# A change to a kernel

A Trainium2 kernel in Tile for eight cores. Each change is traced through the code before it is run; then its result is given, and at the end why.

## The inputs

From the reference program:

~~~python
kernel_name = 'mk_sandwich_d1_jaxref_r4_0dc602'
_drawn_inputs = setup_float32
def setup_float32(seed: int=0):
    np.random.seed(seed)
    _w = jnp.asarray
    def _L0_attn_setup():
        import jax, jax.numpy as jnp
        import numpy as np
        D_MODEL = 256
        NUM_HEADS = 16
        D_K = D_MODEL // NUM_HEADS
        B, S = (4, 512)
        key = jax.random.key(0)
        k1, k2, k3 = jax.random.split(key, 3)
        x = jax.random.normal(k1, (B, S, D_MODEL), dtype=jnp.float32)
        w_qkv = jax.random.normal(k2, (3, NUM_HEADS, D_K, D_MODEL), dtype=jnp.float32) / np.sqrt(D_MODEL)
        w_o = jax.random.normal(k3, (D_MODEL, D_MODEL), dtype=jnp.float32) / np.sqrt(D_MODEL)
        return {'x': x, 'w_qkv': w_qkv, 'w_o': w_o}
    _L0_attn_in = _L0_attn_setup()
    def _L0_ffn_setup():
        import jax, jax.numpy as jnp
        import numpy as np
        D_MODEL, D_FF, RANK = (256, 1024, 64)
        B, S = (4, 1024)
        key = jax.random.key(0)
        ks = jax.random.split(key, 7)
        return {'x': jax.random.normal(ks[0], (B, S, D_MODEL), dtype=jnp.float32), 'U1': jax.random.normal(ks[1], (D_MODEL, RANK), dtype=jnp.float32) * 0.02, 'V1': jax.random.normal(ks[2], (RANK, D_FF), dtype=jnp.float32) * 0.02, 'b1': jnp.zeros((D_FF,), dtype=jnp.float32), 'U2': jax.random.normal(ks[3], (D_FF, RANK), dtype=jnp.float32) * 0.02, 'V2': jax.random.normal(ks[4], (RANK, D_MODEL), dtype=jnp.float32) * 0.02, 'b2': jnp.zeros((D_MODEL,), dtype=jnp.float32)}
    _L0_ffn_in = _L0_ffn_setup()
    _d = {'L0_attn_x': _L0_attn_in['x'], 'L0_attn_w_qkv': _L0_attn_in['w_qkv'], 'L0_attn_w_o': _L0_attn_in['w_o'], 'L0_ffn_U1': _L0_ffn_in['U1'], 'L0_ffn_V1': _L0_ffn_in['V1'], 'L0_ffn_b1': _L0_ffn_in['b1'], 'L0_ffn_U2': _L0_ffn_in['U2'], 'L0_ffn_V2': _L0_ffn_in['V2'], 'L0_ffn_b2': _L0_ffn_in['b2']}
    _x0 = _d['L0_attn_x']
    _d['L0_attn_x'] = jax.random.normal(jax.random.fold_in(jax.random.key(0), 1), (8, 1024, 256), dtype=_x0.dtype)
    del _x0
    return _d
def setup_float32(seed=0):
    import zlib
    import numpy as np
    out = dict(_drawn_inputs(seed))
    spreads = {'L0_ffn_b1': (0.0, 0.1), 'L0_ffn_b2': (0.0, 0.1)}
    factors = {'L0_ffn_U1': 3.59, 'L0_ffn_V1': 3.605}
    for name, (base, spread) in spreads.items():
        noise = np.random.default_rng([zlib.crc32(name.encode()), seed]).standard_normal(out[name].shape)
        drawn = base * np.exp(spread * noise) if base else spread * noise
        out[name] = jnp.asarray(drawn.astype(out[name].dtype))
    for name, factor in factors.items():
        out[name] = (out[name] * factor).astype(out[name].dtype)
    return out
def setup_inputs():
    return {k: jnp.asarray(v).astype(jnp.bfloat16) for k, v in setup_float32(0).items()}
~~~

## The kernel

This version passes the check below.

~~~python
from concourse import mybir
import concourse.bass as bass
from concourse.masks import make_identity
FP = mybir.dt.float32
BF = mybir.dt.bfloat16
AF = mybir.ActivationFunctionType
ALU = mybir.AluOpType
EPS = 1e-5
NCH = 4
CW = 256
def input_shard_spec():
    return {"L0_attn_x": (("core_a", "core_b", "hbm"), None, None)}
def kernel(tc, ins, outs):
    nc = tc.nc
    out = outs[0]
    x_d = ins["L0_attn_x"][0].rearrange("(c t p) m -> c p t m", c=NCH, p=128)
    wqkv_d = ins["L0_attn_w_qkv"].rearrange("q h k m -> (q h k) m").rearrange("(r p) m -> p r m", p=128)
    with tc.sbuf_pool(name="const", bufs=1) as cp, \
         tc.sbuf_pool(name="work", bufs=2) as wp, \
         tc.sbuf_pool(name="ptp", bufs=8) as ptp, \
         tc.psum_pool(name="scp", bufs=3) as scp, \
         tc.psum_pool(name="avp", bufs=1) as avp, \
         tc.psum_pool(name="msp", bufs=1) as msp:
        msb = msp.tile([128, 2, 256], FP, name="msb")
        msn = [0]
        def ms(dt=FP):
            msn[0] += 1
            h = msb[:, msn[0] % 2, :]
            return h if dt == FP else h.bitcast(dt).rearrange("p (a b) -> p a b", a=2)
        xs = [cp.tile([128, 2, 256], BF, name=f"x{c}") for c in range(NCH)]
        wq_sb = cp.tile([128, 6, 256], BF, name="wq_sb")
        wo_sb = cp.tile([128, 2, 256], BF, name="wo_sb")
        u1 = cp.tile([128, 2, 64], BF, name="u1")
        v1 = cp.tile([65, 1024], BF, name="v1")
        u2 = cp.tile([128, 8, 64], BF, name="u2")
        v2 = cp.tile([65, 256], BF, name="v2")
        nc.sync.dma_start(out=xs[0][:], in_=x_d[0])
        nc.scalar.dma_start(out=wq_sb[:], in_=wqkv_d)
        for c in range(1, NCH):
            nc.sync.dma_start(out=xs[c][:], in_=x_d[c])
        nc.sync.dma_start(out=wo_sb[:], in_=ins["L0_attn_w_o"].rearrange("(r p) d -> p r d", p=128))
        nc.sync.dma_start(out=u1[:], in_=ins["L0_ffn_U1"].rearrange("(c p) r -> p c r", p=128))
        nc.sync.dma_start(out=v1[0:64, :], in_=ins["L0_ffn_V1"][:, :])
        nc.sync.dma_start(out=v1[64:65, :], in_=ins["L0_ffn_b1"][:].unsqueeze(0))
        nc.sync.dma_start(out=u2[:], in_=ins["L0_ffn_U2"].rearrange("(c p) r -> p c r", p=128))
        nc.sync.dma_start(out=v2[0:64, :], in_=ins["L0_ffn_V2"][:, :])
        nc.sync.dma_start(out=v2[64:65, :], in_=ins["L0_ffn_b2"][:].unsqueeze(0))
        warm = cp.tile([128, 512], BF, name="warm")
        nc.vector.memset(warm[:], 0.0)
        ident = cp.tile([128, 128], BF, name="ident")
        make_identity(nc, ident[:])
        nhalf = cp.tile([128, 2], FP, name="nhalf")
        nc.gpsimd.memset(nhalf[:], -0.5)
        par = cp.tile([128, 2], FP, name="par")
        wT = cp.tile([128, 3, 2, 256], BF, name="wT")
        woT = cp.tile([128, 2, 256], BF, name="woT")
        va = cp.tile([128, 8, 16, 17], BF, name="va")
        xT = [cp.tile([128, 2, CW], BF, name=f"xT{c}") for c in range(NCH)]
        qs = [cp.tile([128, 2, CW], BF, name=f"qs{c}") for c in range(NCH)]
        qp2 = [cp.tile([128, 2, 8, CW], BF, name=f"qp{c}") for c in range(2)]
        qp = [qp2[c % 2] for c in range(NCH)]
        kT = [cp.tile([128, 2, CW], BF, name=f"kT{c}") for c in range(NCH)]
        x1 = [cp.tile([128, 2, 256], FP, name=f"x1_{c}") for c in range(NCH)]
        nmr = [cp.tile([128, 2], FP, name=f"nmr{c}") for c in range(NCH)]
        res = [cp.tile([128, 2, 256], BF, name=f"res{c}") for c in range(NCH)]
        pT1 = [cp.tile([65, CW], BF, name=f"pT1_{c}") for c in range(NCH)]
        qf = [cp.tile([65, CW], BF, name=f"qf_{c}") for c in range(NCH)]
        every = [cp.tile([128, 8, 512], BF, name=f"ev{c}") for c in range(NCH)]
        nc.vector.memset(qp[0][:], 0.0)
        nc.gpsimd.memset(va[:, :, :, 16:17], 1.0)
        nc.gpsimd.memset(qp[1][:], 0.0)
        for c in range(NCH):
            nc.gpsimd.memset(pT1[c][64:65, :], 1.0)
            nc.gpsimd.memset(qf[c][64:65, :], 1.0)
        def stats(src, tag):
            st = wp.tile([128, 2, 6], FP, name="st" + tag)
            mv = wp.tile([128, 2, 2], FP, name="mv" + tag)
            ve = wp.tile([128, 2], FP, name="ve" + tag)
            rs = wp.tile([128, 2], FP, name="rs" + tag)
            for t in range(2):
                nc.vector.bn_stats(st[:, t, :], src[t])
            for t in range(2):
                nc.vector.bn_aggr(mv[:, t, :], st[:, t, :])
            nc.vector.tensor_scalar(ve[:], mv[:, :, 1], EPS, None, op0=ALU.add)
            nc.gpsimd.tensor_tensor(rs[:], ve[:], nhalf[:], op=ALU.pow)
            return mv, rs
        def ln_T(src, dst, tag):
            mv, rs = stats(src, tag)
            yield 2
            xn = wp.tile([128, 2, 256], BF, name="xn" + tag)
            for t in range(2):
                nc.vector.tensor_scalar(xn[:, t, :], src[t], mv[:, t, 0:1], rs[:, t:t + 1],
                                        op0=ALU.subtract, op1=ALU.mult)
            yield 1
            ps = ms(BF)
            for mc in range(2):
                for t in range(2):
                    nc.tensor.transpose(ps[:, mc, t * 128:(t + 1) * 128], xn[:, t, mc * 128:(mc + 1) * 128], ident[:])
            nc.vector.tensor_copy(dst[:], ps)
            yield 2
        def wtrans(i):
            ps = scp.tile([128, 2, 1024], BF, name="sc")
            for r in range(2):
                for mc in range(2):
                    nc.tensor.transpose(ps[:, 0, mc * 256 + r * 128:mc * 256 + r * 128 + 128],
                                        wq_sb[:, 2 * i + r, mc * 128:(mc + 1) * 128], ident[:])
            dst = wT[:, i, :, :].rearrange("p c d -> p (c d)")
            if i == 1:
                nc.scalar.copy(dst, ps[:, 0, 0:512])
            else:
                nc.vector.tensor_copy(dst, ps[:, 0, 0:512])
        def pad(c):
            for s in range(4):
                for b in range(2):
                    nc.vector.tensor_scalar(qp[c][32 * s:32 * s + 32, :, 2 * s + b, :], qs[c][32 * s:32 * s + 32, :, :],
                                            par[32 * s:32 * s + 32, b:b + 1], None, op0=ALU.mult)
                if s % 2 == 1:
                    yield 1
        def prep(c):
            yield from ln_T([xs[c][:, t, :] for t in range(2)], xT[c], "a")
            big = scp.tile([128, 4, CW], FP, name="sc") if c == 0 else None
            for qk, dst in ((0, qs[c]), (1, kT[c])):
                for T in range(2):
                    ps = big[:, qk * 2 + T, :] if c == 0 else ms()
                    for mc in range(2):
                        nc.tensor.matmul(ps, lhsT=wT[:, qk, mc, T * 128:(T + 1) * 128],
                                         rhs=xT[c][:, mc, :], start=(mc == 0), stop=(mc == 1))
                    if c == 0 and qk == 1:
                        nc.scalar.copy(dst[:, T, :], ps)
                    else:
                        nc.vector.tensor_copy(dst[:, T, :], ps)
                    yield 1
                if qk == 0:
                    yield from pad(c)
            for t in range(2):
                ps = ms()
                for mc in range(2):
                    nc.tensor.matmul(ps, lhsT=xT[c][:, mc, t * 128:(t + 1) * 128], rhs=wT[:, 2, mc, :],
                                     start=(mc == 0), stop=(mc == 1))
                nc.vector.tensor_copy(va[:, 2 * c + t, :, 0:16], ps.rearrange("p (h d) -> p h d", d=16))
                yield 1
        def wo_prep():
            for r in range(2):
                ps = ms(BF)[:, :, 0:128]
                for dc in range(2):
                    nc.tensor.transpose(ps[:, dc, :], wo_sb[:, r, dc * 128:(dc + 1) * 128], ident[:])
                nc.vector.tensor_copy(woT[:, :, r * 128:(r + 1) * 128], ps)
                yield 1
        units = []
        for c in range(NCH):
            for T in range(2):
                units.append((c, T, None, 2 * c + 1))
                for kb in [2 * c] + list(range(2 * c)):
                    for hf in range(2):
                        units.append((c, T, hf, kb))
        N = len(units)
        first_of = {}
        for n, (c, T, hf, kb) in enumerate(units):
            first_of.setdefault((c, T), n)
        last_of = {(c, T): n for n, (c, T, hf, kb) in enumerate(units)}
        st_sc, st_pt, st_av, st_at = {}, {}, {}, {}
        def S(n):
            c, T, hf, kb = units[n]
            sc = scp.tile([128, 1024], FP, name="sc")
            st_sc[n] = sc
            kk = kT[kb // 2][:, T, (kb % 2) * 128:(kb % 2) * 128 + 128]
            for b in range(2):
                rhs = qp[c][:, T, 4 * b:4 * b + 4, 128:] if hf is None else qp[c][:, T, 4 * hf + 2 * b:4 * hf + 2 * b + 2, :]
                nc.tensor.matmul(sc[:, b * 512:(b + 1) * 512], lhsT=kk, rhs=rhs, start=True, stop=True)
        def E(n):
            c, T, hf, kb = units[n]
            sc = st_sc.pop(n)
            pt = ptp.tile([128, 1024], BF, name="pt")
            st_pt[n] = pt
            nc.scalar.activation(pt[:], sc[:], AF.Exp, scale=0.25)
            if kb >= 2 * c:
                v = pt[:].rearrange("p (h q) -> p h q", h=8 if hf is None else 4)[:, :, 0:128]
                nc.gpsimd.affine_select(out=v, in_=v, pattern=[[0, 8 if hf is None else 4], [1, 128]],
                                        base=0, channel_multiplier=-1, compare_op=ALU.is_ge, fill=0.0)
        def A(n):
            c, T, hf, kb = units[n]
            pt = st_pt.pop(n)
            first = n == first_of[c, T]
            last = n == last_of[c, T]
            if first:
                st_av[c, T] = avp.tile([128, 2, 8, 17], FP, name="av")
            av = st_av[c, T]
            heads = range(8) if hf is None else range(4 * hf, 4 * hf + 4)
            for t in ([1] if hf is None else [0, 1]):
                for j, hh in enumerate(heads):
                    blk = pt[:, j * 128:(j + 1) * 128] if hf is None else pt[:, j * 256 + t * 128:j * 256 + t * 128 + 128]
                    nc.tensor.matmul(av[:, t, hh, :], lhsT=blk, rhs=va[:, kb, T * 8 + hh, :],
                                     start=(first and j == 0), stop=last, skip_group_check=True)
            if last:
                if T == 0:
                    st_at[c] = wp.tile([128, 2, 256], BF, name="at")
                rc = wp.tile([128, 2, 8], FP, name="rc")
                nc.vector.reciprocal(rc[:], av[:, :, :, 16])
                nc.vector.tensor_tensor(st_at[c][:, :, T * 128:(T + 1) * 128].rearrange("p t (h d) -> p t h d", d=16), av[:, :, :, 0:16],
                                        rc[:].unsqueeze(3).to_broadcast([128, 2, 8, 16]), op=ALU.mult)
                if T == 1:
                    add(post(c), 2)
        def post(c):
            at = st_at[c]
            aT = wp.tile([128, 2, CW], BF, name="aT")
            ps = ms(BF)
            for dc in range(2):
                for t in range(2):
                    nc.tensor.transpose(ps[:, dc, t * 128:(t + 1) * 128], at[:, t, dc * 128:(dc + 1) * 128], ident[:])
            nc.vector.tensor_copy(aT[:], ps)
            yield 2
            po = []
            for t in range(2):
                ps = ms()
                po.append(ps)
                for dc in range(2):
                    nc.tensor.matmul(ps, lhsT=aT[:, dc, t * 128:(t + 1) * 128], rhs=woT[:, dc, :],
                                     start=(dc == 0), stop=(dc == 1))
            mv, rs = stats(po, "b")
            yield ("hold", 2)
            for t in range(2):
                nc.vector.scalar_tensor_tensor(x1[c][:, t, :], po[t], rs[:, t:t + 1], xs[c][:, t, :], op0=ALU.mult, op1=ALU.add)
            nc.vector.scalar_tensor_tensor(nmr[c][:], mv[:, :, 0], -1.0, rs[:], op0=ALU.mult, op1=ALU.mult)
            yield 1
            hT = wp.tile([128, 2, CW], BF, name="hT")
            yield from ln_T([x1[c][:, t, :] for t in range(2)], hT, "c")
            pp = ms()[0:64, :]
            for mc in range(2):
                nc.tensor.matmul(pp, lhsT=u1[:, mc, :], rhs=hT[:, mc, :], start=(mc == 0), stop=(mc == 1))
            nc.vector.tensor_copy(pT1[c][0:64, :], pp)
            yield 1
        gst = {}
        def ffn_h(c, hf):
            if hf == 0:
                gst[c] = wp.tile([128, 8, CW], BF, name="gs")
            ph = scp.tile([128, 4, CW], FP, name="sc")
            for f in range(4):
                ff = hf * 4 + f
                nc.tensor.matmul(ph[:, f, :], lhsT=v1[:, ff * 128:(ff + 1) * 128], rhs=pT1[c][:], start=True, stop=True)
            nc.scalar.activation(gst[c][:, hf * 4:hf * 4 + 4, :], ph[:], AF.Gelu_apprx_tanh)
        def ffn_o(c):
            gs = gst[c]
            pq = ms()[0:64, :]
            for f in range(8):
                nc.tensor.matmul(pq, lhsT=u2[:, f, :], rhs=gs[:, f, :], start=(f == 0), stop=(f == 7))
            nc.vector.tensor_copy(qf[c][0:64, :], pq)
            yield 2
            pf = []
            for t in range(2):
                ps = ms()
                pf.append(ps)
                nc.tensor.matmul(ps, lhsT=qf[c][:, t * 128:(t + 1) * 128], rhs=v2[:], start=True, stop=True)
            mv, rs = stats(pf, "d")
            yield ("hold", 2)
            cst = wp.tile([128, 2], FP, name="cst")
            nc.vector.tensor_tensor(cst[:], mv[:, :, 0], rs[:], op=ALU.mult)
            nc.vector.tensor_tensor(cst[:], nmr[c][:], cst[:], op=ALU.subtract)
            ft = wp.tile([128, 2, 256], FP, name="ft")
            for t in range(2):
                nc.vector.scalar_tensor_tensor(ft[:, t, :], pf[t], rs[:, t:t + 1], x1[c][:, t, :], op0=ALU.mult, op1=ALU.add)
            for t in range(2):
                nc.vector.tensor_scalar(res[c][:, t, :], ft[:, t, :], cst[:, t:t + 1], None, op0=ALU.add)
            yield 1
        bg = []
        now = [0]
        held = []
        def add(gen, d=0, front=False):
            e = [now[0] + d, gen]
            bg.insert(0, e) if front else bg.append(e)
            return e
        def advance(e):
            try:
                r = next(e[1])
            except StopIteration:
                if e in bg:
                    bg.remove(e)
                return False
            if isinstance(r, tuple):
                held.append(e)
                r = r[1]
            e[0] = now[0] + r
            return True
        def step(force=False):
            if held:
                if force or held[0][0] <= now[0]:
                    advance(held.pop())
                return
            for e in list(bg):
                if force or e[0] <= now[0]:
                    if advance(e):
                        if e in bg:
                            bg.remove(e)
                            bg.append(e)
                        return
        def finish(e):
            while held:
                advance(held.pop())
            while advance(e):
                while held:
                    advance(held.pop())
        with tc.manual_schedule(engines={mybir.EngineType.PE, mybir.EngineType.Activation, mybir.EngineType.DVE}):
            nc.vector.tensor_reduce(par[:], ident[:].rearrange("p (s b d) -> p b s d", b=2, d=16), op=ALU.add, axis=mybir.AxisListType.XY)
            wps = scp.tile([128, 512], FP, name="sc")
            for _ in range(10):
                nc.tensor.matmul(wps[:], lhsT=warm[:, 0:128], rhs=warm[:], start=True, stop=True)
            p0 = [0, prep(0)]
            advance(p0)
            advance(p0)
            for i in range(3):
                wtrans(i)
            finish(p0)
            pe = {1: add(prep(1))}
            step()
            S(0)
            S(1)
            queue = []
            ready_av = 0
            for n in range(N):
                now[0] = n
                if n + 2 < N:
                    if units[n + 2][0] != units[n + 1][0]:
                        finish(pe[units[n + 2][0]])
                    S(n + 2)
                E(n)
                queue.append(n)
                k = 0
                while queue and queue[0] <= n - 2 and k < 2:
                    m = queue[0]
                    if m == first_of[units[m][0], units[m][1]] and n < ready_av:
                        break
                    A(queue.pop(0))
                    k += 1
                    if m == last_of[units[m][0], units[m][1]]:
                        ready_av = n + 2
                c = units[n][0]
                if n == first_of[c, 0] and c + 1 < NCH:
                    if c + 1 not in pe:
                        pe[c + 1] = add(prep(c + 1), 0, True)
                    if c == 0:
                        add(wo_prep(), 8)
                step()
                if c == 0:
                    step()
            while queue:
                A(queue.pop(0))
            tasks = [(cc_, hf) for cc_ in range(NCH - 1) for hf in range(2)]
            for k in range(len(tasks)):
                step(True)
                step(True)
                ffn_h(*tasks[k])
                if tasks[k][1] == 1:
                    add(ffn_o(tasks[k][0]))
            while bg:
                step(True)
            for hf in range(2):
                ffn_h(NCH - 1, hf)
            finish(add(ffn_o(NCH - 1)))
        with tc.collective(replica_groups=[list(range(8))], shared_outs=[e[:] for e in every], sems=4) as cc:
            for c in range(NCH):
                cc.remote_dma_broadcast_einops(every[c][:], res[c][:].rearrange("p t m -> p (t m)"), remote_sem=cc.sems[c], repeat="R p f -> S p R f")
            for c in range(NCH):
                cc.wait_inc(cc.sems[c], 16, acquire=[every[c][:]])
        od = out.rearrange("r (c t p) m -> c p r t m", c=NCH, p=128)
        for c in range(NCH):
            ev = every[c][:].rearrange("p r (t m) -> p r t m", t=2)
            for t in range(2):
                eng = nc.sync if t == 0 else nc.scalar
                eng.dma_start(out=od[c][:, :, t, :], in_=ev[:, :, t, :])
~~~

## The check

Each version is built for the chip and then run in the instruction-level simulator with its race detector on. The run must end, and the outputs must be finite and agree with the reference within bounds. A version can fail by a data race, a semaphore race, a deadlock, NaN or inf, wrong values, a read of memory that it has not written, or a refusal by the build. The simulator fills memory that was never written with NaN and refuses most reads of bytes that still belong to an earlier tile. Tile gives a tile its slot at its first write; tiles of one tag take their slots in the order in which the code first writes them, while other ready work may be reordered; a deadlock over slots is found when the kernel is built. The race detector takes semaphore waits and drains, with what follows from them, as order. Queue order serves between TensorE's matmuls and transposes, except in the row-tile case below; on another engine it does not order a compute instruction's write after an earlier compute instruction's read, whatever the distance. It also counts as data races, when nothing orders them, two engines on one PSUM bank and 32-partition quadrant, reads included; two matmuls from different row tiles of one tiling mode into one bank and quadrant; and two Pool instructions in which different Q7 cores both read or both write the same 16 partitions, the cores being counted from each operand's start partition. A wait on an engine's compute instruction covers its earlier compute instructions. Most reads of SBUF or PSUM bytes last written under another tensor's name are refused, padding included.

## Change 1, to the kernel above

~~~diff
--- before.py
+++ after.py
@@ -21,12 +21,9 @@
          tc.psum_pool(name="scp", bufs=3) as scp, \
          tc.psum_pool(name="avp", bufs=1) as avp, \
          tc.psum_pool(name="msp", bufs=1) as msp:
-        msb = msp.tile([128, 2, 256], FP, name="msb")
-        msn = [0]
         def ms(dt=FP):
-            msn[0] += 1
-            h = msb[:, msn[0] % 2, :]
-            return h if dt == FP else h.bitcast(dt).rearrange("p (a b) -> p a b", a=2)
+            t = msp.tile([128, 512], FP, name="ms")
+            return t[:] if dt == FP else t[:, 0:256].bitcast(dt)
         xs = [cp.tile([128, 2, 256], BF, name=f"x{c}") for c in range(NCH)]
         wq_sb = cp.tile([128, 6, 256], BF, name="wq_sb")
         wo_sb = cp.tile([128, 2, 256], BF, name="wo_sb")
@@ -46,11 +43,8 @@
         nc.sync.dma_start(out=v2[0:64, :], in_=ins["L0_ffn_V2"][:, :])
         nc.sync.dma_start(out=v2[64:65, :], in_=ins["L0_ffn_b2"][:].unsqueeze(0))
         warm = cp.tile([128, 512], BF, name="warm")
-        nc.vector.memset(warm[:], 0.0)
         ident = cp.tile([128, 128], BF, name="ident")
-        make_identity(nc, ident[:])
         nhalf = cp.tile([128, 2], FP, name="nhalf")
-        nc.gpsimd.memset(nhalf[:], -0.5)
         par = cp.tile([128, 2], FP, name="par")
         wT = cp.tile([128, 3, 2, 256], BF, name="wT")
         woT = cp.tile([128, 2, 256], BF, name="woT")
@@ -61,43 +55,42 @@
         qp = [qp2[c % 2] for c in range(NCH)]
         kT = [cp.tile([128, 2, CW], BF, name=f"kT{c}") for c in range(NCH)]
         x1 = [cp.tile([128, 2, 256], FP, name=f"x1_{c}") for c in range(NCH)]
-        nmr = [cp.tile([128, 2], FP, name=f"nmr{c}") for c in range(NCH)]
-        res = [cp.tile([128, 2, 256], BF, name=f"res{c}") for c in range(NCH)]
-        pT1 = [cp.tile([65, CW], BF, name=f"pT1_{c}") for c in range(NCH)]
-        qf = [cp.tile([65, CW], BF, name=f"qf_{c}") for c in range(NCH)]
-        every = [cp.tile([128, 8, 512], BF, name=f"ev{c}") for c in range(NCH)]
-        nc.vector.memset(qp[0][:], 0.0)
-        nc.gpsimd.memset(va[:, :, :, 16:17], 1.0)
-        nc.gpsimd.memset(qp[1][:], 0.0)
-        for c in range(NCH):
-            nc.gpsimd.memset(pT1[c][64:65, :], 1.0)
-            nc.gpsimd.memset(qf[c][64:65, :], 1.0)
+        nmr = [cp.tile([128, 2], FP, name=f"nmr{c}") for c in range(5)]
+        res = [cp.tile([128, 2, 256], BF, name=f"res{c}") for c in range(5)]
+        pT1 = [cp.tile([65, CW], BF, name=f"pT1_{c}") for c in range(5)]
+        qf = [cp.tile([65, CW], BF, name=f"qf_{c}") for c in range(5)]
+        every = [cp.tile([128, 8, 512 if c < 3 else 256], BF, name=f"ev{c}") for c in range(5)]
         def stats(src, tag):
+            k = len(src)
             st = wp.tile([128, 2, 6], FP, name="st" + tag)
             mv = wp.tile([128, 2, 2], FP, name="mv" + tag)
             ve = wp.tile([128, 2], FP, name="ve" + tag)
             rs = wp.tile([128, 2], FP, name="rs" + tag)
-            for t in range(2):
+            for t in range(k):
                 nc.vector.bn_stats(st[:, t, :], src[t])
-            for t in range(2):
+            for t in range(k):
                 nc.vector.bn_aggr(mv[:, t, :], st[:, t, :])
-            nc.vector.tensor_scalar(ve[:], mv[:, :, 1], EPS, None, op0=ALU.add)
-            nc.gpsimd.tensor_tensor(rs[:], ve[:], nhalf[:], op=ALU.pow)
+            nc.vector.tensor_scalar(ve[:, 0:k], mv[:, 0:k, 1], EPS, None, op0=ALU.add)
+            nc.gpsimd.tensor_tensor(rs[:, 0:k], ve[:, 0:k], nhalf[:, 0:k], op=ALU.pow)
             return mv, rs
         def ln_T(src, dst, tag):
+            k = len(src)
             mv, rs = stats(src, tag)
             yield 2
             xn = wp.tile([128, 2, 256], BF, name="xn" + tag)
-            for t in range(2):
+            for t in range(k):
                 nc.vector.tensor_scalar(xn[:, t, :], src[t], mv[:, t, 0:1], rs[:, t:t + 1],
                                         op0=ALU.subtract, op1=ALU.mult)
             yield 1
-            ps = ms(BF)
+            to_T([xn[:, t, :] for t in range(k)], dst)
+            yield 2
+        def to_T(src, dst):
+            k = len(src)
+            ps = ms(BF)[:, 0:256 * k].rearrange("p (a q) -> p a q", a=2)
             for mc in range(2):
-                for t in range(2):
-                    nc.tensor.transpose(ps[:, mc, t * 128:(t + 1) * 128], xn[:, t, mc * 128:(mc + 1) * 128], ident[:])
-            nc.vector.tensor_copy(dst[:], ps)
-            yield 2
+                for t in range(k):
+                    nc.tensor.transpose(ps[:, mc, t * 128:(t + 1) * 128], src[t][:, mc * 128:(mc + 1) * 128], ident[:])
+            nc.vector.tensor_copy(dst, ps)
         def wtrans(i):
             ps = scp.tile([128, 2, 1024], BF, name="sc")
             for r in range(2):
@@ -105,161 +98,163 @@
                     nc.tensor.transpose(ps[:, 0, mc * 256 + r * 128:mc * 256 + r * 128 + 128],
                                         wq_sb[:, 2 * i + r, mc * 128:(mc + 1) * 128], ident[:])
             dst = wT[:, i, :, :].rearrange("p c d -> p (c d)")
-            if i == 1:
-                nc.scalar.copy(dst, ps[:, 0, 0:512])
-            else:
-                nc.vector.tensor_copy(dst, ps[:, 0, 0:512])
-        def pad(c):
-            for s in range(4):
-                for b in range(2):
-                    nc.vector.tensor_scalar(qp[c][32 * s:32 * s + 32, :, 2 * s + b, :], qs[c][32 * s:32 * s + 32, :, :],
-                                            par[32 * s:32 * s + 32, b:b + 1], None, op0=ALU.mult)
-                if s % 2 == 1:
-                    yield 1
+            (nc.vector.tensor_copy if i == 2 else nc.scalar.copy)(dst, ps[:, 0, 0:512])
+        def pad_op(eng, c, s_, b, T):
+            eng.tensor_scalar(qp[c][32 * s_:32 * s_ + 32, T, 2 * s_ + b, :], qs[c][32 * s_:32 * s_ + 32, T, :],
+                              par[32 * s_:32 * s_ + 32, b:b + 1], None, op0=ALU.mult)
         def prep(c):
             yield from ln_T([xs[c][:, t, :] for t in range(2)], xT[c], "a")
-            big = scp.tile([128, 4, CW], FP, name="sc") if c == 0 else None
+            big = scp.tile([128, 2, 2, CW], FP, name="sc")
             for qk, dst in ((0, qs[c]), (1, kT[c])):
                 for T in range(2):
-                    ps = big[:, qk * 2 + T, :] if c == 0 else ms()
                     for mc in range(2):
-                        nc.tensor.matmul(ps, lhsT=wT[:, qk, mc, T * 128:(T + 1) * 128],
+                        nc.tensor.matmul(big[:, qk, T, :], lhsT=wT[:, qk, mc, T * 128:(T + 1) * 128],
                                          rhs=xT[c][:, mc, :], start=(mc == 0), stop=(mc == 1))
-                    if c == 0 and qk == 1:
-                        nc.scalar.copy(dst[:, T, :], ps)
+                if c == 0 and qk == 1:
+                    for T in range(2):
+                        nc.scalar.copy(dst[:, T, :], big[:, qk, T, :])
+                elif c == 0:
+                    nc.vector.tensor_copy(dst[:, 0, :], big[:, qk, 0, :])
+                    nc.scalar.copy(dst[:, 1, :], big[:, qk, 1, :])
+                else:
+                    nc.vector.tensor_copy(dst[:], big[:, qk, :, :])
+                yield 1
+                if qk == 0:
+                    if c == 0:
+                        for s_ in range(4):
+                            for b in range(2):
+                                pad_op(nc.vector, c, s_, b, 0)
+                                pad_op(nc.gpsimd, c, s_, b, 1)
                     else:
-                        nc.vector.tensor_copy(dst[:, T, :], ps)
+                        for s_ in range(4):
+                            for b in range(2):
+                                pad_op(nc.vector if s_ < 2 else nc.gpsimd, c, s_, b, slice(0, 2))
                     yield 1
-                if qk == 0:
-                    yield from pad(c)
+            ps = ms().rearrange("p (t d) -> p t d", t=2)
             for t in range(2):
-                ps = ms()
                 for mc in range(2):
-                    nc.tensor.matmul(ps, lhsT=xT[c][:, mc, t * 128:(t + 1) * 128], rhs=wT[:, 2, mc, :],
+                    nc.tensor.matmul(ps[:, t, :], lhsT=xT[c][:, mc, t * 128:(t + 1) * 128], rhs=wT[:, 2, mc, :],
                                      start=(mc == 0), stop=(mc == 1))
-                nc.vector.tensor_copy(va[:, 2 * c + t, :, 0:16], ps.rearrange("p (h d) -> p h d", d=16))
-                yield 1
+            nc.vector.tensor_copy(va[:, 2 * c:2 * c + 2, :, 0:16], ps.rearrange("p t (h d) -> p t h d", d=16))
+            yield 2
         def wo_prep():
+            ps = ms(BF).rearrange("p (a b) -> p a b", a=2)
             for r in range(2):
-                ps = ms(BF)[:, :, 0:128]
                 for dc in range(2):
-                    nc.tensor.transpose(ps[:, dc, :], wo_sb[:, r, dc * 128:(dc + 1) * 128], ident[:])
-                nc.vector.tensor_copy(woT[:, :, r * 128:(r + 1) * 128], ps)
-                yield 1
+                    nc.tensor.transpose(ps[:, dc, r * 128:(r + 1) * 128], wo_sb[:, r, dc * 128:(dc + 1) * 128], ident[:])
+            nc.vector.tensor_copy(woT[:], ps)
+            yield 2
         units = []
-        for c in range(NCH):
-            for T in range(2):
-                units.append((c, T, None, 2 * c + 1))
-                for kb in [2 * c] + list(range(2 * c)):
-                    for hf in range(2):
-                        units.append((c, T, hf, kb))
+        for i in range(8):
+            units += [(i, 0, i), (i, 1, i)] + [(i, T, kb) for T in range(2) for kb in range(i)]
         N = len(units)
-        first_of = {}
-        for n, (c, T, hf, kb) in enumerate(units):
-            first_of.setdefault((c, T), n)
-        last_of = {(c, T): n for n, (c, T, hf, kb) in enumerate(units)}
+        first_of, last_of = {}, {}
+        for n, u in enumerate(units):
+            first_of.setdefault(u[0], n)
+            last_of[u[0]] = n
+        pieces = [(0, 1), (2, 3), (4, 5), (6,), (7,)]
+        piece_of = {i: k for k, p in enumerate(pieces) for i in p}
         st_sc, st_pt, st_av, st_at = {}, {}, {}, {}
         def S(n):
-            c, T, hf, kb = units[n]
-            sc = scp.tile([128, 1024], FP, name="sc")
+            i, T, kb = units[n]
+            sc = scp.tile([128, 8, 128], FP, name="sc")
             st_sc[n] = sc
             kk = kT[kb // 2][:, T, (kb % 2) * 128:(kb % 2) * 128 + 128]
             for b in range(2):
-                rhs = qp[c][:, T, 4 * b:4 * b + 4, 128:] if hf is None else qp[c][:, T, 4 * hf + 2 * b:4 * hf + 2 * b + 2, :]
-                nc.tensor.matmul(sc[:, b * 512:(b + 1) * 512], lhsT=kk, rhs=rhs, start=True, stop=True)
+                nc.tensor.matmul(sc[:, 4 * b:4 * b + 4, :], lhsT=kk, rhs=qp[i // 2][:, T, 4 * b:4 * b + 4, (i % 2) * 128:(i % 2) * 128 + 128],
+                                 start=True, stop=True)
         def E(n):
-            c, T, hf, kb = units[n]
+            i, T, kb = units[n]
             sc = st_sc.pop(n)
-            pt = ptp.tile([128, 1024], BF, name="pt")
+            pt = ptp.tile([128, 8, 128], BF, name="pt")
             st_pt[n] = pt
             nc.scalar.activation(pt[:], sc[:], AF.Exp, scale=0.25)
-            if kb >= 2 * c:
-                v = pt[:].rearrange("p (h q) -> p h q", h=8 if hf is None else 4)[:, :, 0:128]
-                nc.gpsimd.affine_select(out=v, in_=v, pattern=[[0, 8 if hf is None else 4], [1, 128]],
+            if kb == i:
+                nc.gpsimd.affine_select(out=pt[:], in_=pt[:], pattern=[[0, 8], [1, 128]],
                                         base=0, channel_multiplier=-1, compare_op=ALU.is_ge, fill=0.0)
         def A(n):
-            c, T, hf, kb = units[n]
+            i, T, kb = units[n]
             pt = st_pt.pop(n)
-            first = n == first_of[c, T]
-            last = n == last_of[c, T]
+            first, last = n == first_of[i], n == last_of[i]
             if first:
-                st_av[c, T] = avp.tile([128, 2, 8, 17], FP, name="av")
-            av = st_av[c, T]
-            heads = range(8) if hf is None else range(4 * hf, 4 * hf + 4)
-            for t in ([1] if hf is None else [0, 1]):
-                for j, hh in enumerate(heads):
-                    blk = pt[:, j * 128:(j + 1) * 128] if hf is None else pt[:, j * 256 + t * 128:j * 256 + t * 128 + 128]
-                    nc.tensor.matmul(av[:, t, hh, :], lhsT=blk, rhs=va[:, kb, T * 8 + hh, :],
-                                     start=(first and j == 0), stop=last, skip_group_check=True)
+                st_av[i] = avp.tile([128, 16, 17], FP, name="av")
+            av = st_av[i]
+            for hh in range(8):
+                nc.tensor.matmul(av[:, T * 8 + hh, :], lhsT=pt[:, hh, :], rhs=va[:, kb, T * 8 + hh, :],
+                                 start=(first and hh == 0), stop=last, skip_group_check=True)
             if last:
-                if T == 0:
-                    st_at[c] = wp.tile([128, 2, 256], BF, name="at")
-                rc = wp.tile([128, 2, 8], FP, name="rc")
-                nc.vector.reciprocal(rc[:], av[:, :, :, 16])
-                nc.vector.tensor_tensor(st_at[c][:, :, T * 128:(T + 1) * 128].rearrange("p t (h d) -> p t h d", d=16), av[:, :, :, 0:16],
-                                        rc[:].unsqueeze(3).to_broadcast([128, 2, 8, 16]), op=ALU.mult)
-                if T == 1:
-                    add(post(c), 2)
-        def post(c):
-            at = st_at[c]
+                p = piece_of[i]
+                t = pieces[p].index(i)
+                if t == 0:
+                    st_at[p] = wp.tile([128, 2, 256], BF, name="at")
+                rc = wp.tile([128, 16], FP, name="rc")
+                nc.vector.reciprocal(rc[:], av[:, :, 16])
+                nc.vector.tensor_tensor(st_at[p][:, t, :].rearrange("p (h d) -> p h d", d=16), av[:, :, 0:16],
+                                        rc[:].unsqueeze(2).to_broadcast([128, 16, 16]), op=ALU.mult)
+                if t == len(pieces[p]) - 1:
+                    add(post(p), 2)
+        def tok(tile_list, p):
+            return [tile_list[i // 2][:, i % 2, :] for i in pieces[p]]
+        def post(p):
+            k = len(pieces[p])
+            W = 128 * k
+            at = st_at[p]
             aT = wp.tile([128, 2, CW], BF, name="aT")
-            ps = ms(BF)
-            for dc in range(2):
-                for t in range(2):
-                    nc.tensor.transpose(ps[:, dc, t * 128:(t + 1) * 128], at[:, t, dc * 128:(dc + 1) * 128], ident[:])
-            nc.vector.tensor_copy(aT[:], ps)
-            yield 2
-            po = []
-            for t in range(2):
-                ps = ms()
-                po.append(ps)
+            to_T([at[:, t, :] for t in range(k)], aT[:, :, 0:W])
+            yield 2
+            ps = ms().rearrange("p (t m) -> p t m", t=2)
+            for t in range(k):
                 for dc in range(2):
-                    nc.tensor.matmul(ps, lhsT=aT[:, dc, t * 128:(t + 1) * 128], rhs=woT[:, dc, :],
+                    nc.tensor.matmul(ps[:, t, :], lhsT=aT[:, dc, t * 128:(t + 1) * 128], rhs=woT[:, dc, :],
                                      start=(dc == 0), stop=(dc == 1))
-            mv, rs = stats(po, "b")
+            mv, rs = stats([ps[:, t, :] for t in range(k)], "b")
             yield ("hold", 2)
-            for t in range(2):
-                nc.vector.scalar_tensor_tensor(x1[c][:, t, :], po[t], rs[:, t:t + 1], xs[c][:, t, :], op0=ALU.mult, op1=ALU.add)
-            nc.vector.scalar_tensor_tensor(nmr[c][:], mv[:, :, 0], -1.0, rs[:], op0=ALU.mult, op1=ALU.mult)
+            xr, x1r = tok(xs, p), tok(x1, p)
+            for t in range(k):
+                nc.vector.scalar_tensor_tensor(x1r[t], ps[:, t, :], rs[:, t:t + 1], xr[t], op0=ALU.mult, op1=ALU.add)
+            nc.vector.scalar_tensor_tensor(nmr[p][:, 0:k], mv[:, 0:k, 0], -1.0, rs[:, 0:k], op0=ALU.mult, op1=ALU.mult)
             yield 1
             hT = wp.tile([128, 2, CW], BF, name="hT")
-            yield from ln_T([x1[c][:, t, :] for t in range(2)], hT, "c")
-            pp = ms()[0:64, :]
+            yield from ln_T(x1r, hT[:, :, 0:W], "c")
+            pp = ms()[0:64, 0:W]
             for mc in range(2):
-                nc.tensor.matmul(pp, lhsT=u1[:, mc, :], rhs=hT[:, mc, :], start=(mc == 0), stop=(mc == 1))
-            nc.vector.tensor_copy(pT1[c][0:64, :], pp)
+                nc.tensor.matmul(pp, lhsT=u1[:, mc, :], rhs=hT[:, mc, 0:W], start=(mc == 0), stop=(mc == 1))
+            nc.vector.tensor_copy(pT1[p][0:64, 0:W], pp)
             yield 1
         gst = {}
-        def ffn_h(c, hf):
-            if hf == 0:
-                gst[c] = wp.tile([128, 8, CW], BF, name="gs")
-            ph = scp.tile([128, 4, CW], FP, name="sc")
-            for f in range(4):
-                ff = hf * 4 + f
-                nc.tensor.matmul(ph[:, f, :], lhsT=v1[:, ff * 128:(ff + 1) * 128], rhs=pT1[c][:], start=True, stop=True)
-            nc.scalar.activation(gst[c][:, hf * 4:hf * 4 + 4, :], ph[:], AF.Gelu_apprx_tanh)
-        def ffn_o(c):
-            gs = gst[c]
-            pq = ms()[0:64, :]
+        def ffn_h(p):
+            k = len(pieces[p])
+            W = 128 * k
+            gst[p] = wp.tile([128, 8, CW], BF, name="gs")
+            for hf in range(k):
+                ph = scp.tile([128, 8 // k, W], FP, name="sc")
+                for f in range(8 // k):
+                    ff = hf * (8 // k) + f
+                    nc.tensor.matmul(ph[:, f, :], lhsT=v1[:, ff * 128:(ff + 1) * 128], rhs=pT1[p][:, 0:W], start=True, stop=True)
+                nc.scalar.activation(gst[p][:, hf * (8 // k):(hf + 1) * (8 // k), 0:W], ph[:], AF.Gelu_apprx_tanh)
+        def ffn_o(p):
+            k = len(pieces[p])
+            W = 128 * k
+            gs = gst[p]
+            pq = ms()[0:64, 0:W]
             for f in range(8):
-                nc.tensor.matmul(pq, lhsT=u2[:, f, :], rhs=gs[:, f, :], start=(f == 0), stop=(f == 7))
-            nc.vector.tensor_copy(qf[c][0:64, :], pq)
-            yield 2
-            pf = []
-            for t in range(2):
-                ps = ms()
-                pf.append(ps)
-                nc.tensor.matmul(ps, lhsT=qf[c][:, t * 128:(t + 1) * 128], rhs=v2[:], start=True, stop=True)
-            mv, rs = stats(pf, "d")
+                nc.tensor.matmul(pq, lhsT=u2[:, f, :], rhs=gs[:, f, 0:W], start=(f == 0), stop=(f == 7))
+            nc.vector.tensor_copy(qf[p][0:64, 0:W], pq)
+            yield 2
+            ps = ms().rearrange("p (t m) -> p t m", t=2)
+            for t in range(k):
+                nc.tensor.matmul(ps[:, t, :], lhsT=qf[p][:, t * 128:(t + 1) * 128], rhs=v2[:], start=True, stop=True)
+            mv, rs = stats([ps[:, t, :] for t in range(k)], "d")
             yield ("hold", 2)
             cst = wp.tile([128, 2], FP, name="cst")
-            nc.vector.tensor_tensor(cst[:], mv[:, :, 0], rs[:], op=ALU.mult)
-            nc.vector.tensor_tensor(cst[:], nmr[c][:], cst[:], op=ALU.subtract)
+            nc.vector.tensor_tensor(cst[:, 0:k], mv[:, 0:k, 0], rs[:, 0:k], op=ALU.mult)
+            nc.vector.tensor_tensor(cst[:, 0:k], nmr[p][:, 0:k], cst[:, 0:k], op=ALU.subtract)
             ft = wp.tile([128, 2, 256], FP, name="ft")
-            for t in range(2):
-                nc.vector.scalar_tensor_tensor(ft[:, t, :], pf[t], rs[:, t:t + 1], x1[c][:, t, :], op0=ALU.mult, op1=ALU.add)
-            for t in range(2):
-                nc.vector.tensor_scalar(res[c][:, t, :], ft[:, t, :], cst[:, t:t + 1], None, op0=ALU.add)
+            x1r = tok(x1, p)
+            for t in range(k):
+                nc.vector.scalar_tensor_tensor(ft[:, t, :], ps[:, t, :], rs[:, t:t + 1], x1r[t], op0=ALU.mult, op1=ALU.add)
+            for t in range(k):
+                nc.vector.tensor_scalar(res[p][:, t, :], ft[:, t, :], cst[:, t:t + 1], None, op0=ALU.add)
             yield 1
         bg = []
         now = [0]
@@ -298,71 +293,90 @@
             while advance(e):
                 while held:
                     advance(held.pop())
-        with tc.manual_schedule(engines={mybir.EngineType.PE, mybir.EngineType.Activation, mybir.EngineType.DVE}):
+        with tc.manual_schedule(engines={mybir.EngineType.PE, mybir.EngineType.Activation, mybir.EngineType.DVE, mybir.EngineType.Pool}):
+            nc.vector.memset(warm[:], 0.0)
+            make_identity(nc, ident[:])
+            nc.gpsimd.memset(nhalf[:], -0.5)
+            nc.vector.memset(qp[0][:, 0, :, :], 0.0)
+            nc.gpsimd.memset(qp[0][:, 1, :, :], 0.0)
+            wps = avp.tile([128, 512], FP, name="av")
+            def heat(k):
+                for _ in range(k):
+                    nc.tensor.matmul(wps[:], lhsT=warm[:, 0:128], rhs=warm[:], start=True, stop=True)
+            heat(10)
             nc.vector.tensor_reduce(par[:], ident[:].rearrange("p (s b d) -> p b s d", b=2, d=16), op=ALU.add, axis=mybir.AxisListType.XY)
-            wps = scp.tile([128, 512], FP, name="sc")
-            for _ in range(10):
-                nc.tensor.matmul(wps[:], lhsT=warm[:, 0:128], rhs=warm[:], start=True, stop=True)
             p0 = [0, prep(0)]
             advance(p0)
-            advance(p0)
-            for i in range(3):
+            for i in range(2):
                 wtrans(i)
-            finish(p0)
+            heat(2)
+            advance(p0)
+            advance(p0)
+            heat(3)
+            advance(p0)
+            advance(p0)
+            advance(p0)
             pe = {1: add(prep(1))}
             step()
             S(0)
+            nc.gpsimd.memset(qp[1][:, 0, :, :], 0.0)
             S(1)
+            wtrans(2)
+            advance(p0)
+            nc.gpsimd.memset(va[:, :, :, 16:17], 1.0)
+            nc.gpsimd.memset(qp[1][:, 1, :, :], 0.0)
+            step()
+            for c in range(5):
+                nc.vector.memset(pT1[c][64:65, :], 1.0)
+                nc.vector.memset(qf[c][64:65, :], 1.0)
             queue = []
             ready_av = 0
             for n in range(N):
                 now[0] = n
                 if n + 2 < N:
-                    if units[n + 2][0] != units[n + 1][0]:
-                        finish(pe[units[n + 2][0]])
+                    i2 = units[n + 2][0]
+                    if n + 2 == first_of[i2] and i2 % 2 == 0:
+                        finish(pe[i2 // 2])
                     S(n + 2)
                 E(n)
-                queue.append(n)
+                i = units[n][0]
+                queue.append((n, n + (3 if units[n][2] == i else 2)))
                 k = 0
-                while queue and queue[0] <= n - 2 and k < 2:
-                    m = queue[0]
-                    if m == first_of[units[m][0], units[m][1]] and n < ready_av:
+                while queue and queue[0][1] <= n and k < 2:
+                    m = queue[0][0]
+                    if m == first_of[units[m][0]] and n < ready_av:
                         break
-                    A(queue.pop(0))
+                    A(m)
+                    queue.pop(0)
                     k += 1
-                    if m == last_of[units[m][0], units[m][1]]:
+                    if m == last_of[units[m][0]]:
                         ready_av = n + 2
-                c = units[n][0]
-                if n == first_of[c, 0] and c + 1 < NCH:
-                    if c + 1 not in pe:
-                        pe[c + 1] = add(prep(c + 1), 0, True)
-                    if c == 0:
-                        add(wo_prep(), 8)
+                if n == first_of[i] and i in (2, 4):
+                    pe[i // 2 + 1] = add(prep(i // 2 + 1), 0, True)
+                if n == 4:
+                    add(wo_prep(), 2, True)
                 step()
-                if c == 0:
+                if n < 6:
                     step()
             while queue:
-                A(queue.pop(0))
-            tasks = [(cc_, hf) for cc_ in range(NCH - 1) for hf in range(2)]
-            for k in range(len(tasks)):
+                A(queue.pop(0)[0])
+            for p in range(4):
                 step(True)
                 step(True)
-                ffn_h(*tasks[k])
-                if tasks[k][1] == 1:
-                    add(ffn_o(tasks[k][0]))
+                ffn_h(p)
+                add(ffn_o(p))
             while bg:
                 step(True)
-            for hf in range(2):
-                ffn_h(NCH - 1, hf)
-            finish(add(ffn_o(NCH - 1)))
-        with tc.collective(replica_groups=[list(range(8))], shared_outs=[e[:] for e in every], sems=4) as cc:
-            for c in range(NCH):
-                cc.remote_dma_broadcast_einops(every[c][:], res[c][:].rearrange("p t m -> p (t m)"), remote_sem=cc.sems[c], repeat="R p f -> S p R f")
-            for c in range(NCH):
+            ffn_h(4)
+            finish(add(ffn_o(4)))
+        with tc.collective(replica_groups=[list(range(8))], shared_outs=[e[:] for e in every], sems=5) as cc:
+            for c in range(5):
+                W = 256 * len(pieces[c])
+                cc.remote_dma_broadcast_einops(every[c][:], res[c][:].rearrange("p t m -> p (t m)")[:, 0:W], remote_sem=cc.sems[c], repeat="R p f -> S p R f")
+            for c in range(5):
                 cc.wait_inc(cc.sems[c], 16, acquire=[every[c][:]])
-        od = out.rearrange("r (c t p) m -> c p r t m", c=NCH, p=128)
-        for c in range(NCH):
-            ev = every[c][:].rearrange("p r (t m) -> p r t m", t=2)
-            for t in range(2):
+        od = out.rearrange("r (i p) m -> i p r m", p=128)
+        for c in range(5):
+            for t, i in enumerate(pieces[c]):
                 eng = nc.sync if t == 0 else nc.scalar
-                eng.dma_start(out=od[c][:, :, t, :], in_=ev[:, :, t, :])
+                eng.dma_start(out=od[i], in_=every[c][:, :, t * 256:(t + 1) * 256])
~~~

### Trace

1. Hunks in order.
 - `ms`: one persistent `msb` with two halves becomes a `[128,512]` FP tile per call, tag "ms", bufs=1 (one bank).
 - Setup memsets and `make_identity` move into the manual block. `nmr`, `res`, `pT1`, `qf`, `every` become five pieces.
 - `stats`, `ln_T`, `to_T` take k = 1 or 2.
 - `prep`: q and k go to one `big` "sc" tile for every c; pads are split between Vector and Pool; V is one bank and one copy.
 - `units`: per 128-row block i. `av` is `[128,16,17]`; `post` and `ffn` run per piece (0,1),(2,3),(4,5),(6),(7).
 - Schedule: Pool joins the manual engines, `wps` moves to tag "av", and A is due 2 or 3 units late.
 - Collective: five broadcasts, `sems=5`; output DMAs go per block.

2. PSUM space. "sc" is 4 KiB, two banks, times 3 = 6. "av" is 1: `wps` is 2048 B and av is 16*17*4 = 1088 B. "ms" is 1. Total 8 banks of 8. `every` is 3*8192 + 2*4096 = 32768 B per partition, as before. Space closes.

3. Prologue order. The `prep(0)` segments are stats, xn, to_T, q, pads, k, V. The calls are one advance, wtrans 0 and 1, two advances, then three (q, pads, k), then `S(0)`, `S(1)`, `wtrans(2)`, one advance (V). So `wT[:,2]` is written before V reads it, and `kT[0]`, `qp[0]` before `S(0)`. `memset(va[:, :, :, 16:17], 1.0)` precedes the first A. `par` reduces `ident` after `make_identity`, and both halves of `qp[0]` are zeroed before the pads.

4. Does "ms" with one slot deadlock? Only `post` and `ffn_o` keep an "ms" tile over a yield, at `yield ("hold", 2)`. While `held` is non-empty, `step` advances only that generator, and `finish` drains it first. The direct code between (S, A, `ffn_h`) uses other tags. V, `to_T`, `pp` and `pq` write and read inside one segment. This closes.

5. Does `big` deadlock "sc"? With prep(2), `big` starts after E(n), when units n+1 and n+2 hold the other two slots. The next `S(n+3)` must then wait for `E(n+1)`, which stands later in the code. E(n+1) is on Activation and needs only S(n+1) and a "pt" slot. Eight "pt" slots exist and the queue holds about four units, so its freeing A is earlier on TensorE. Activation does not wait for S(n+3), so there is no cycle. For prep(1), `first_of[2]` = 6, so `finish(pe[1])` runs at n=4 with only units 4 and 5 live; `big` takes the third slot.

6. `av` flags. One tile covers 16 heads in one bank; `start=(first and hh == 0)` clears the bank's bits once, and the Trainium skill's PSUM page says a later matmul without it overwrites where the bit is clear. Unit (i,0,i) is first, and all other columns are first written with clear bits. kb covers i and 0..i-1 for both T. For i=7 the last unit is (7,1,6), N = 72. `wps` finishes before the first A and is never read.

7. Two engines in one bank. For c=0, `nc.vector.tensor_copy(dst[:, 0, :], big[:, qk, 0, :])` and `nc.scalar.copy(dst[:, 1, :], big[:, qk, 1, :])` read the same 2 KiB bank. Does anything order them? Both go through one tile, and Tile serializes a same-bank pair of two engines within a tensor, so the second waits for the first.

8. Pool cores. Pads start at partition 32*s_, so cores 0 and 1 write them, while the memsets of `qp` used cores by all 128 partitions. Is the overlap ordered?
 - c=0: the `qp[0][:, 1]` memset precedes the `pow` of prep(0). Vector's xn waits on that `pow`, then transposes, matmuls, the Activation copy of qs, then the pad: a chain of waits.
 - c=1: the `pow` of prep(1) comes before the `qp[1]` memsets, so that chain does not cover them. But A(0) runs at n=3 and waits for `affine_select` of unit 0, a Pool instruction after both memsets. The q matmuls of prep(1) come at n=4 behind A(0) on TensorE; the pad waits for their copy. Ordered.
 - c=2 and 3 reuse those buffers with the same core mapping, far behind later waits. `par` and `qs` are read by the same two cores for each s_.
 The zeros stay, since pads rewrite only their own slots.

9. Reuse of `qp`. Prep(2) starts at n=6, when all S of i=0,1 are issued; prep(3) starts at `first_of[4]` = 20, when all S of i=2,3 are issued. The writers wait for those TensorE reads through the tile. `pe[2]` and `pe[3]` are finished before S of i=4 and i=6.

10. `woT` before `post(0)`? `wo_prep` is due at 6; prep(2) enters in front at 6 and takes that step, so wo_prep runs at 7. Unit 5 ends i=1 and its A comes at n=7 or later, so post(0) starts no sooner than 9. Closed.

11. Is `pT1[3]` written before `ffn_h(3)`? `last_of[6]` = 55, its A runs at n=57, and post(3) is due at 59. Segments fall at 59, 61, 63, 64, 66, 67, 69; `pp` is copied at 69 and N ends at 71. post(2), added near 43, is over by about 57, and prep(3) ended at 40. So pieces 0 to 3 are ready. post(4) is added in the drain and emptied by `while bg` before `ffn_h(4)`.

12. "gs" has two slots and only two steps now separate pieces. p=0: post(4) twice, then held. p=1: post(4) twice, leaving ffn_o(0) at the front. p=2: ffn_o(0) reads gs(0), then post(4); `ffn_h(2)` reuses that slot. p=3: ffn_o(1) reads gs(1), then ffn_o(0) goes on to its hold; `ffn_h(3)` follows. `ffn_h(4)` follows the rest. No forward wait arises.

13. k=1 shapes. `to_T` views 256 BF as (2,128); `ffn_h` makes `[128,8,128]`, 4 KiB. Unwritten halves of `hT`, `gs`, `res` and `mv` are cut by `0:W` or `0:k`. Rows 64 of `pT1` and `qf` are memset whole by Vector. The broadcast takes 256 columns into `[128,8,256]`, and `od[i]` matches.

14. Operand legality. Pool pads touch only SBUF, with equal start partitions. `to_T` receives `xT[c]` as a bare tile in `tensor_copy(dst, ps)`, where other lines use `[:]`; whether the builder accepts that is not shown and remains a small risk. The five remote semaphores are each waited to 16.

15. Weighing: no fault followed to a failure. The riskiest new access is the Pool pad onto Pool-memset `qp[1]`, closed by A(0)'s wait on `affine_select` ahead of `finish(pe[1])`. The forward slot wait in step 5 and the bare tile are the residual doubts. The forecast is a pass.

Verdict before the run: it passes the check (chance of passing: 77 in 100).

### Result

The version passed the check.

## Why change 1 passed

A near version read memory that it had not written, or went out of bounds:

~~~text
concourse.bass_interp.WorkerFailure: Worker process crashed during simulation: 1 (exit code 1), 2 (exit code 1), 3 (exit code 1), 4 (exit code 1), 5 (exit code 1), 6 (exit code 1), 7 (exit code 1), 8 (exit code 1)
Worker 1 raised RuntimeError: Attempt to read data for sbuf tensor woT_139 (id: 21) accessed memory that's uninitialized
(The other workers' errors are in this exception's `raised`, and on stderr.)
~~~

From that version to this one:

~~~diff
--- before.py
+++ after.py
@@ -354,6 +354,6 @@
                 if n == first_of[i] and i in (2, 4):
                     pe[i // 2 + 1] = add(prep(i // 2 + 1), 0, True)
-                if n == 6:
-                    add(wo_prep(), 6)
+                if n == 4:
+                    add(wo_prep(), 2, True)
                 step()
                 if n < 6:
~~~

The rule comes from the code and the message: background work runs in the order that `step` emits it, and a read emitted before the only write of its bytes has nothing to wait for. `woT` is written only in `wo_prep`, by `nc.vector.tensor_copy(woT[:], ps)`, and read in the second segment of `post(0)`, by `rhs=woT[:, dc, :]`.

In the passing version `add(wo_prep(), 2, True)` at n=4 makes it due at 6, in front. `prep(2)` goes in front of it at 6 and takes that step; `wo_prep` does its whole work at 7. Unit 5's A also runs at 7 and adds `post(0)`, due at 9; its first segment runs at 9 and its `woT` matmuls at 11. The write is four units ahead.

In the near version `add(wo_prep(), 6)` at n=6 is due at 12. By the same count `post(0)` still reaches its matmuls at 11, so the read is emitted before `wo_prep` is due; the hold that follows in `post(0)` takes the steps at 12 and 13, and the write is emitted at 14. That fits "sbuf tensor woT_139 ... accessed memory that's uninitialized". The message names the tensor, not the instruction; the matmul in `post(0)` is the only kind of reader printed.

In the kernel before the change, `add(wo_prep(), 8)` at n=0 gave the same order of writer before reader.

On a chip. No chip run of this version is shown, and a pass in the simulator leaves that open.

The trace in hindsight. The forecast was right. Step 10 decided it: it found `wo_prep` at 7 and `post(0)` no sooner than 9, the order that the near version loses.

Step 11 says "prep(3) ended at 40". Counting the steps from n=20 against `post(1)` and its hold, its V segment runs at 34 and the generator ends at 36, so `finish(pe[3])` at 40 finds nothing to do; the conclusion of that step is unaffected.

The pass settles the doubt in step 14 about the bare `xT[c]` handed to `tensor_copy(dst, ps)`, and the slot wait in step 5.

To carry over. When work is emitted by a step-counted background scheduler, compute for each once-written tile the step at which its writer is emitted and the step at which its first reader is, since shortening the units before the reader can bring the read forward past a writer with a fixed delay.
